# A change to a kernel

A Trainium2 kernel in raw Bass. Each change is traced through the code before it is run; then its result is given, and at the end why.

## The inputs

The reference program's inputs, by name, type and shape:

~~~text
L0_attn_x: float32 [1, 1024, 256]
L0_attn_wq: float32 [256, 2048]
L0_attn_w_down: float32 [256, 128]
L0_attn_w_up: float32 [128, 4096]
L0_attn_wo: float32 [2048, 256]
L0_ffn_router_w: float32 [64, 256]
L0_ffn_w1: float32 [64, 96, 256]
L0_ffn_v1: float32 [64, 96, 256]
L0_ffn_w2: float32 [64, 96, 256]
L0_c: float32 [1, 256]
L0_wmod: float32 [256, 1536]
L1_attn_ln_gamma: float32 [256]
L1_attn_ln_beta: float32 [256]
L1_attn_expand: float32 [1088, 256]
L1_attn_project: float32 [256, 512]
L1_attn_pos_mult: float32 []
L1_ffn_gate_w: float32 [8, 256]
L1_ffn_expert_wg: float32 [8, 352, 256]
L1_ffn_expert_wd: float32 [8, 256, 176]
L1_ffn_shared_wg: float32 [704, 256]
L1_ffn_shared_wd: float32 [256, 352]
L1_c: float32 [1, 256]
L1_wmod: float32 [256, 1536]
~~~

## The kernel

This version passes the check below. Parts that the changes do not touch are left out, as marked.

~~~python
from contextlib import ExitStack
import concourse.bass as bass
from concourse import mybir
F32 = mybir.dt.float32
F32R = mybir.dt.float32r
BF16 = mybir.dt.bfloat16
ALU = mybir.AluOpType
ACT = mybir.ActivationFunctionType
AX = mybir.AxisListType.X
P = 128
T = 1024
NT = T // P
D = 256
KD = D // P
# ... lines 15 to 20 stand in the diff
NSB = SLOTS // P
EPB = P // C0
QK1, EXP1 = D // 8, 2 * D
E1, K1, I1 = 8, 2, 176
SI1 = 2 * I1
def wait_pos(eng, sem, count):
    if not isinstance(count, int) or count > 0:
        eng.wait_ge(sem, count)
def modulation(nc, sb, src, cst, modv, x_res, load_sem):
    with ExitStack() as ctx:
        c_col = ctx.enter_context(nc.sbuf_tensor("c_col", [P, 2, KD], F32))
        s_col = ctx.enter_context(nc.sbuf_tensor("s_col", [P, 2, KD], F32))
        s_wide = ctx.enter_context(nc.sbuf_tensor("s_wide", [P, 2, KD, P], F32))
        wmod = ctx.enter_context(nc.sbuf_tensor("wmod", [P, 2, KD, 6 * D], F32))
        gneg = ctx.enter_context(nc.sbuf_tensor("gneg", [P, 2, 2, D], F32))
        gsign = ctx.enter_context(nc.sbuf_tensor("gsign", [P, 2, 2, D], F32))
        ps = [ctx.enter_context(nc.psum_tensor(f"mod_ps{i}", [P, 512], F32)) for i in range(6)]
        c_loaded, wmod_loaded, const_loaded = (nc.alloc_semaphore(n) for n in ("c_loaded", "wmod_loaded", "const_loaded"))
        silu_done, wide_done, mod_ready, mod_copied, gate_step = (
            nc.alloc_semaphore(n) for n in ("silu_done", "wide_done", "mod_ready", "mod_copied", "gate_step"))
        with nc.Block() as block:
            @block.sync
            def _(sp):
                for l in range(2):
                    sp.dma_start(c_col[:, l, :], src[f"L{l}_c"].rearrange("o (k p) -> p (o k)", p=P),
                                 allow_slow_non_contiguous=True).then_inc(c_loaded, 16)
                for l in range(2):
                    sp.dma_start(wmod[:, l], src[f"L{l}_wmod"].rearrange("(k p) n -> p k n", p=P)).then_inc(wmod_loaded, 16)
                sp.dma_start(x_res[:], src["L0_attn_x"].rearrange("o (n p) d -> p (o n) d", p=P)).then_inc(load_sem, 16)
                for dst, name in cst:
                    sp.dma_start(dst, src[name]).then_inc(const_loaded, 16)
                sp.wait_ge(load_sem, 16)
                sp.wait_ge(const_loaded, 16 * len(cst))
            @block.scalar
            def _(act):
                act.wait_ge(c_loaded, 32)
                act.activation(s_col[:], c_col[:], ACT.Silu).then_inc(silu_done, 1)
            @block.tensor
            def _(pe):
                pe.wait_ge(wmod_loaded, 32)
                pe.wait_ge(wide_done, 4)
                for l in range(2):
                    for n in range(3):
                        for k in range(KD):
                            mm = pe.matmul(ps[3 * l + n][:], s_wide[:, l, k, :], wmod[:, l, k, n * 512:(n + 1) * 512],
                                           start=(k == 0), stop=(k == KD - 1))
                        mm.then_inc(mod_ready, 1)
            @block.vector
            def _(dve):
                dve.wait_ge(silu_done, 1)
                for l in range(2):
                    for k in range(KD):
                        dve.tensor_copy(s_wide[:, l, k, :], s_col[:, l, k:k + 1].to_broadcast([P, P])).then_inc(wide_done, 1)
                for l in range(2):
                    for n in range(3):
                        dve.wait_ge(mod_ready, 3 * l + n + 1)
                        dve.tensor_copy(modv[:, l, n * 512:(n + 1) * 512], ps[3 * l + n][:]).then_inc(mod_copied, 1)
                dve.wait_ge(mod_copied, 6)
                m = modv[:].rearrange("p l (a b d) -> p l a b d", a=2, b=3)
                dve.tensor_scalar(m[:, :, :, 1, :], m[:, :, :, 1, :], 1.0, None, ALU.add).then_inc(gate_step, 1)
                dve.tensor_scalar(gneg[:], m[:, :, :, 2, :], -1.0, 0.25, ALU.mult, ALU.max).then_inc(gate_step, 1)
                dve.tensor_scalar(gsign[:], m[:, :, :, 2, :], 0.0, 2.0, ALU.is_ge, ALU.mult).then_inc(gate_step, 1)
# ... lines 83 to 86 left out
                for l in range(2):
                    dve.scalar_tensor_tensor(m[:, l, :, 2, :], gsign[:, l], -1.0, gneg[:, l], ALU.add, ALU.mult).then_inc(gate_step, 1)
                dve.wait_ge(gate_step, 7)
def norm_tiles(nc, tag, x, scale, shift, h, hT, ident, eps_col):
    with ExitStack() as ctx:
# ... lines 92 to 96 left out
        ps = [ctx.enter_context(nc.psum_tensor(f"{tag}_ps{i}", [P, 512], F32)) for i in range(4)]
# ... lines 98 to 100 left out
        with nc.Block() as block:
            @block.vector
            def _(dve):
                for t in range(NT):
                    dve.bn_stats(stats[:, t, :], x[:, t, :]).then_inc(stats_done, 1)
                for t in range(NT):
                    dve.wait_ge(stats_done, t + 1)
                    dve.bn_aggr(mv[:, t, :], stats[:, t, :]).then_inc(mv_done, 1)
                dve.wait_ge(mv_done, NT)
                for t in range(NT):
                    dve.scalar_tensor_tensor(z[:, t, :], x[:, t, :], mv[:, t, 0:1], scale, ALU.subtract, ALU.mult).then_inc(z_done, 1)
                    if t == 1:
                        dve.wait_ge(std_done, 1)
                        dve.reciprocal(rstd[:], std[:]).then_inc(rstd_done, 1)
                dve.wait_ge(rstd_done, 1)
                for t in range(NT):
                    dve.wait_ge(z_done, t + 1)
                    dve.scalar_tensor_tensor(h[:, t, :], z[:, t, :], rstd[:, t:t + 1], shift, ALU.mult, ALU.add).then_inc(h_done, 1)
            @block.scalar
            def _(act):
                act.wait_ge(mv_done, NT)
                act.activation(std[:], mv[:, :, 1], ACT.Sqrt, bias=eps_col[:]).then_inc(std_done, 1)
                if hT is not None:
                    for t in range(NT):
                        act.wait_ge(turned, t + 1)
                        act.activation(hT[:, :, t * P:(t + 1) * P], ps[t % 4][:, 0:KD * P].rearrange("p (k c) -> p k c", k=KD),
                                       ACT.Copy).then_inc(copied, 1)
            @block.tensor
            def _(pe):
                if hT is not None:
                    for t in range(NT):
                        pe.wait_ge(h_done, t + 1)
                        if t >= 4:
                            pe.wait_ge(copied, t - 3)
                        for k in range(KD):
                            mm = pe.transpose(ps[t % 4][:, k * P:(k + 1) * P], h[:, t, k * P:(k + 1) * P], ident[:])
                        mm.then_inc(turned, 1)
def latent(nc, src, hT, ckvT, w_down):
    with ExitStack() as ctx:
        ps = [ctx.enter_context(nc.psum_tensor(f"lat_ps{i}", [P, 512], F32)) for i in range(2)]
        lat_ready, lat_copied = nc.alloc_semaphore("lat_ready"), nc.alloc_semaphore("lat_copied")
        with nc.Block() as block:
            @block.tensor
            def _(pe):
                for c in range(2):
                    for k in range(KD):
                        mm = pe.matmul(ps[c][:], w_down[:, k, :], hT[:, k, c * 512:(c + 1) * 512], start=(k == 0), stop=(k == KD - 1))
                    mm.then_inc(lat_ready, 1)
            @block.vector
            def _(dve):
                for c in range(2):
                    dve.wait_ge(lat_ready, c + 1)
                    dve.tensor_copy(ckvT[:, c * 512:(c + 1) * 512], ps[c][:]).then_inc(lat_copied, 1)
def attention0(nc, src, hT, ckvT, outT, rope, ident, ident_b, mask_b):
    with ExitStack() as ctx:
        def sb(name, shape, dt=F32):
            return ctx.enter_context(nc.sbuf_tensor(name, shape, dt))
        def ps(name):
            return ctx.enter_context(nc.psum_tensor(name, [P, 512], F32))
        w_q = [sb(f"w_q{b}", [P, KD, DH]) for b in range(2)]
        w_kv = [sb(f"w_kv{b}", [P, 2 * DH]) for b in range(2)]
        qkT = [sb(f"qkT{b}", [P, 2, T]) for b in range(2)]
# ... lines 163 to 169 stand in the diff
        s_ps = [ctx.enter_context(nc.psum_tensor(f"s_ps{b}", [P, 2, 512], F32)) for b in range(2)]
        t_ps, o_ps, pj_ps = [ps("t_ps0"), ps("t_ps1")], ps("o_ps"), ps("pj_ps")
        def sem(n):
            return nc.alloc_semaphore("a0_" + n)
        w_ready = [sem("w_ready0"), sem("w_ready1")]
        proj_done, ab_done, v_done, rope_done, qk_turned, qk_copied = (
            sem(n) for n in ("proj_done", "ab_done", "v_done", "rope_done", "qk_turned", "qk_copied"))
        s_ready, max_done, exp_done, recip_done, norm_done = (
            sem(n) for n in ("s_ready", "max_done", "exp_done", "recip_done", "norm_done"))
        t_ready = [sem("t_ready0"), sem("t_ready1")]
        t_copied = [sem("t_copied0"), sem("t_copied1")]
        pv_done, o_copied, pool_steps = sem("pv_done"), sem("o_copied"), sem("pool_steps")
        wq_d = src["wq_split"].rearrange("(k p) n -> p k n", p=P)
        wkv_d = src["L0_attn_w_up"]
        def scores_view(slot, i):
            w = (i + 1) * P
            if w <= 512:
                return s_ps[slot][:, 0:1, 0:w], [(0, 0, w)]
            return s_ps[slot][:, 0:2, 0:w // 2], [(0, 0, w // 2), (1, w // 2, w)]
        def steps(eng, step):
            for i in range(NT):
                step(0, i, 0)
            with eng.Fori(0, (H - 2) // 2) as pair:
                for u in (1, 2):
                    for i in range(NT):
# ... lines 195 to 201 stand in the diff
                h, i, u = h - 1, i + NT, 1 - u
            if i >= NT:
                h, i, u = h + 1, i - NT, 1 - u
            return h, i, u, h * NT + i
        def real(h):
            return not isinstance(h, int) or 0 <= h < H
        with nc.Block() as block:
            @block.sync
            def _(sp):
                def load(h, b):
                    wait_pos(sp, proj_done, NT * (h - 1))
                    sp.dma_start(w_q[b][:], wq_d[:, :, bass.ds(h * DH, DH)]).then_inc(w_ready[b], 16)
                    sp.dma_start(w_kv[b][:], wkv_d[:, bass.ds(h * 2 * DH, 2 * DH)]).then_inc(w_ready[b], 16)
                load(0, 0)
                load(1, 1)
                with sp.Fori(1, H // 2) as pair:
                    for b in range(2):
                        load(2 * pair + b, b)
# ... lines 220 to 245 stand in the diff
                        _, parts = scores_view(i % 2, i)
                        d0 = i * P
                        for bank, lo, hi in parts:
                            last = hi == (i + 1) * P
                            if last:
                                pe.matmul(s_ps[i % 2][:, bank, d0 - lo:d0 - lo + P], ident_b[:], mask_b[:],
                                          start=True, stop=False, skip_group_check=True)
                            mm = pe.matmul(s_ps[i % 2][:, bank, 0:hi - lo], qkT[u][:, 0, i * P:(i + 1) * P],
                                           qkT[u][:, 1, lo:hi], start=not last, stop=True, skip_group_check=True)
                        mm.then_inc(s_ready, 1)
                    if real(hp):
                        pe.wait_ge(norm_done, g - 1)
# ... lines 258 to 268 stand in the diff
                        pe.wait_ge(t_copied[0], g - 1)
# ... lines 270 to 282 stand in the diff
            def _(dve):
                def rope_products(i, n, b):
                    dve.wait_ge(proj_done, n + 1)
                    wait_pos(dve, rope_done, n - 1)
                    x = pj_ps[:, 0:2 * DH].rearrange("p (a d) -> p a d", a=2)
                    half = DH // 2
                    dve.tensor_tensor(rope_a[b][:], x, rope[:, 0, i], ALU.mult)
                    dve.tensor_tensor(rope_b[b][:, :, 0:half], x[:, :, half:DH], rope[:, 1, i, :, 0:half], ALU.mult)
                    dve.tensor_tensor(rope_b[b][:, :, half:DH], x[:, :, 0:half], rope[:, 1, i, :, half:DH],
                                      ALU.mult).then_inc(ab_done, 1)
# ... lines 293 to 299 stand in the diff
                                          negate=True).then_inc(max_done, 1)
                    if real(hp):
                        dve.wait_ge(t_ready[0], g - 1)
                        wait_pos(dve, pv_done, g - 3)
                        w = min(tp + 1, 4)
                        dve.tensor_copy(probsT[tp % 2][:, 0:w, :], t_ps[0][:, 0:w * P].rearrange("p (a c) -> p a c", a=w))\
# ... lines 306 to 317 stand in the diff
            @block.scalar
# ... lines 319 to 325 stand in the diff
                    act.activation(v_sb[u][:, i, :], pj_ps[:, 2 * DH:3 * DH], ACT.Copy).then_inc(v_done, 1)
# ... lines 327 to 336 stand in the diff
                        out = probs[i % 4][:, 0:(i + 1) * P].rearrange("p (a c) -> p a c", a=len(parts))
                        act.activation(out, view, ACT.Exp, bias=nmax[:, i % 4:i % 4 + 1],
                                       accum_out=rowsum[:, i % 4:i % 4 + 1]).then_inc(exp_done, 1)
                    if real(hp) and tp >= 4:
                        act.wait_ge(t_ready[1], hp * 4 + tp - 3)
                        wait_pos(act, pv_done, g - 3)
# ... lines 343 to 373 stand in the diff
        wo = ctx.enter_context(nc.sbuf_tensor("wo", [P, H, D], F32))
        part = [ctx.enter_context(nc.sbuf_tensor(f"wo_part{i}", [P, D], F32)) for i in range(2)]
        ps = [ctx.enter_context(nc.psum_tensor(f"wo_ps{i}", [P, 512], F32)) for i in range(2)]
        wo_loaded, y_ready, gated, added = (nc.alloc_semaphore(n) for n in ("wo_loaded", "wo_ready", "wo_gated", "wo_added"))
        with nc.Block() as block:
            @block.sync
            def _(sp):
                sp.dma_start(wo[:], src["L0_attn_wo"].rearrange("(h p) d -> p h d", p=P)).then_inc(wo_loaded, 16)
            @block.tensor
            def _(pe):
                pe.wait_ge(wo_loaded, 16)
                for t in range(NT):
                    if t >= 2:
                        pe.wait_ge(gated, t - 1)
                    for h in range(H):
                        mm = pe.matmul(ps[t % 2][:, 0:D], outT[:, h, t * P:(t + 1) * P], wo[:, h, :], start=(h == 0), stop=(h == H - 1))
                    mm.then_inc(y_ready, 1)
            @block.vector
            def _(dve):
                for t in range(NT):
                    dve.wait_ge(y_ready, t + 1)
                    dve.tensor_tensor(part[t % 2][:], ps[t % 2][:, 0:D], gate, ALU.mult).then_inc(gated, 1)
                    dve.wait_ge(gated, t + 1)
                    dve.tensor_tensor(x_res[:, t, :], x_res[:, t, :], part[t % 2][:], ALU.add).then_inc(added, 1)
def route0(nc, src, h, hT, hw_hi, hw_lo, onehot, posT, ident):
    with ExitStack() as ctx:
        def sb(name, shape, dt=F32):
            return ctx.enter_context(nc.sbuf_tensor(name, shape, dt))
        def sem(n):
            return nc.alloc_semaphore("r0_" + n)
        rw = sb("rw", [P, KD, E0])
        ones_b, before_b = sb("ones_b", [P, P], BF16), sb("before_b", [P, P], BF16)
        slot_c = sb("slot_c", [P, C0])
        nmax, total, inv = sb("r_nmax", [P, NT]), sb("r_total", [P, NT]), sb("r_inv", [P, NT])
        shifted, ex, marked = sb("r_shifted", [P, NT, E0]), sb("r_ex", [P, NT, E0]), sb("r_marked", [P, NT, E0])
        top = sb("r_top", [P, NT, K0])
        chosen, chosen_b = sb("r_chosen", [P, NT, E0]), sb("r_chosen_b", [P, NT, E0], BF16)
        off, place = sb("r_off", [P, NT, E0]), sb("r_place", [P, NT, E0])
        wts = sb("r_wts", [P, NT, E0])
        ps = [ctx.enter_context(nc.psum_tensor(f"r_ps{i}", [P, 512], F32)) for i in range(4)]
        loaded, logits_ready, shifted_done, exp_done, step_done, chosen_done, pos_ready, place_done, turned, split_hi = (
            sem(n) for n in ("loaded", "logits_ready", "shifted_done", "exp_done", "step_done", "chosen_done", "pos_ready",
                             "place_done", "turned", "split_hi"))
        logits = ps[0][:].rearrange("p (n e) -> p n e", n=NT)
        pos = ps[1][:].rearrange("p (n e) -> p n e", n=NT)
        with nc.Block() as block:
            @block.sync
            def _(sp):
                sp.dma_start(rw[:], src["router_t"]).then_inc(loaded, 16)
                sp.dma_start(ones_b[:], src["ones_b"]).then_inc(loaded, 16)
                sp.dma_start(before_b[:], src["before_b"]).then_inc(loaded, 16)
                sp.dma_start(slot_c[:], src["slot_c"]).then_inc(loaded, 16)
            @block.tensor
            def _(pe):
                pe.wait_ge(loaded, 64)
                for n in range(NT):
                    for k in range(KD):
# ... lines 431 to 439 left out
                for n in range(NT):
                    mm = pe.transpose(ps[2 + n // 4][0:E0, (n % 4) * P:(n % 4 + 1) * P], place[:, n, :], ident[:])
# ... lines 442 to 444 left out
            def _(act):
                act.wait_ge(shifted_done, 1)
                act.activation(ex[:], shifted[:], ACT.Exp).then_inc(exp_done, 1)
# ... lines 448 to 454 left out
            def _(dve):
# ... lines 456 to 462 left out
                dve.tensor_tensor(shifted[:], logits, nmax[:].unsqueeze(2).to_broadcast([P, NT, E0]), ALU.add).then_inc(shifted_done, 1)
                dve.wait_ge(exp_done, 1)
# ... lines 465 to 472 left out
                after(dve.tensor_tensor(wts[:], ex[:], chosen[:], ALU.mult))
                after(dve.tensor_reduce(total[:], wts[:], AX, ALU.add))
                after(dve.reciprocal(inv[:], total[:]))
                after(dve.tensor_tensor(wts[:], wts[:], inv[:].unsqueeze(2).to_broadcast([P, NT, E0]), ALU.mult))
                after(dve.tensor_scalar(off[:], chosen[:], -100.0, 100.0, ALU.mult, ALU.add))
                dve.wait_ge(pos_ready, 1)
                after(dve.tensor_tensor(off[:], off[:], pos, ALU.add))
                after(dve.tensor_scalar(place[:], off[:], 200.0, None, ALU.min))
                dve.sem_inc(place_done, 1)
# ... lines 482 to 492 left out
def gather0(nc, src, hw_hi, hw_lo, onehot, xgT, wg):
    with ExitStack() as ctx:
        own = ctx.enter_context(nc.sbuf_tensor("own_b", [P, SLOTS], BF16))
        ps = [ctx.enter_context(nc.psum_tensor(f"g_ps{i}", [P, 512], F32)) for i in range(4)]
        own_loaded, g_ready, g_copied = (nc.alloc_semaphore(n) for n in ("own_loaded", "g_ready", "g_copied"))
        groups = [(s, k) for s in range(SLOTS // 512) for k in range(KD + 1)]
        with nc.Block() as block:
# ... lines 500 to 513 left out
            def _(dve):
                dve.wait_ge(own_loaded, 16)
                for q, (s, k) in enumerate(groups):
# ... lines 517 to 520 left out
                    else:
                        dve.tensor_tensor(wg[:, cols], ps[q % 4][:], own[:, cols], ALU.mult).then_inc(g_copied, 1)
def experts0(nc, src, xgT, wg, posT, gate, x_res):
    with ExitStack() as ctx:
        def sb(name, shape, dt=F32):
            return ctx.enter_context(nc.sbuf_tensor(name, shape, dt))
# ... lines 527 to 555 left out
        def real(b):
            return not isinstance(b, int) or 0 <= b < NSB
        with nc.Block() as block:
# ... lines 559 to 573 left out
            def _(pe):
# ... lines 575 to 578 left out
                def step(b, u):
                    if real(b):
# ... lines 581 to 592 left out
                    if real(b - 1):
# ... lines 594 to 599 left out
                    if real(b - 2):
# ... lines 601 to 612 left out
            def _(act):
                def step(b, u):
                    if real(b):
# ... lines 616 to 618 left out
                    if real(b - 1):
# ... lines 620 to 624 left out
            def _(dve):
                def step(b, u):
                    if real(b):
                        dve.wait_ge(sil_done, b + 1)
                        dve.tensor_tensor(act_v[u % 2][:], sil[u % 2][:], up_ps[0:F0, P:2 * P], ALU.mult).then_inc(act_v_done, 1)
                        dve.wait_ge(act_v_done, b + 1)
                        wait_pos(dve, y_ready, b - 1)
                        dve.tensor_tensor(act_w[u % 2][:], act_v[u % 2][:], up_ps[0:F0, 2 * P:3 * P], ALU.mult).then_inc(act_done, 1)
# ... lines 633 to 637 left out
                    if real(b - 1):
# ... lines 639 to 643 left out
                for t in range(NT):
                    dve.tensor_tensor(part[t % 2][:], sum_ps[:, t // 2, t % 2, :], gate, ALU.mult).then_inc(gated, 1)
                    dve.wait_ge(gated, t + 1)
                    dve.tensor_tensor(x_res[:, t, :], x_res[:, t, :], part[t % 2][:], ALU.add).then_inc(added, 1)
def project1(nc, src, hT, qT, kT, value, catT, bias, mask_b):
    LOC, VAL, PRE = 2 * QK1, 2 * QK1 + EXP1 - D, EXP1
    with ExitStack() as ctx:
        def sb(name, shape, dt=F32):
            return ctx.enter_context(nc.sbuf_tensor(name, shape, dt))
# ... lines 653 to 658 left out
        ps = [ctx.enter_context(nc.psum_tensor(f"p1_ps{i}", [P, 512], F32)) for i in range(8)]
        w_loaded, pos_loaded, pos_abs, pos_ln, pos_step = (sem(n) for n in ("w_loaded", "pos_loaded", "pos_abs", "pos_ln", "pos_step"))
        qk_ready, qk_copied, v_ready, v_gate, v_done, l_ready, l_gate, l_done = (
            sem(n) for n in ("qk_ready", "qk_copied", "v_ready", "v_gate", "v_done", "l_ready", "l_gate", "l_done"))
        with nc.Block() as block:
# ... lines 664 to 669 left out
            def _(pe):
# ... lines 671 to 679 left out
                for t in range(NT):
                    if t >= 2:
                        pe.wait_ge(v_done, t - 1)
# ... lines 683 to 686 left out
                for q in range(4):
                    c, half = q // 2, q % 2
                    pe.wait_ge(qk_copied, 4)
# ... lines 690 to 696 left out
            def _(act):
# ... lines 698 to 701 left out
                for t in range(NT):
                    act.wait_ge(v_ready, t + 1)
                    if t >= 2:
                        act.wait_ge(v_done, t - 1)
# ... lines 706 to 712 left out
            def _(dve):
                dve.wait_ge(pos_loaded, 32)
                dve.scalar_tensor_tensor(pos_e[:, 0:1], pm[:], -1.0, pm[:], ALU.mult, ALU.min).then_inc(pos_abs, 1)
# ... lines 716 to 718 left out
                dve.tensor_tensor(pos_s[:, 1:2], pos_s[:, 0:1], pos_l[:], ALU.add).then_inc(pos_step, 1)
                for j in range(2):
                    for c in range(2):
                        dve.wait_ge(qk_ready, 2 * j + c + 1)
                        dve.tensor_scalar((kT if j else qT)[:, c * 512:(c + 1) * 512], ps[2 * j + c][0:QK1, :],
                                          1.0 if j else QK1 ** -0.5, None, ALU.mult).then_inc(qk_copied, 1)
                dve.wait_ge(pos_step, 2)
                dve.tensor_scalar(bias[:], bias[:], pos_s[:, 1:2], None, ALU.mult).then_inc(pos_step, 1)
                dve.wait_ge(pos_step, 3)
                dve.tensor_tensor(bias[:, T - P:T], bias[:, T - P:T], mask_b[:], ALU.add).then_inc(pos_step, 1)
                for t in range(NT):
                    dve.wait_ge(v_gate, t + 1)
                    dve.tensor_tensor(value[:, t, :], gate_v[t % 2][:], ps[4 + t % 2][:, 0:D], ALU.mult).then_inc(v_done, 1)
                for q in range(4):
                    c, half = q // 2, q % 2
                    dve.wait_ge(l_gate, q + 1)
                    dve.tensor_tensor(catT[:, c, half * 512:(half + 1) * 512], gate_l[q % 2][:], ps[2 * (q % 2)][:],
                                      ALU.mult).then_inc(l_done, 1)
def attend1(nc, src, qT, kT, value, catT, bias, hm, gate, x_res, ident):
    with ExitStack() as ctx:
        def sb(name, shape, dt=F32):
            return ctx.enter_context(nc.sbuf_tensor(name, shape, dt))
# ... lines 741 to 744 left out
        probs = [sb(f"probs1_{i}", [P, T]) for i in range(3)]
        probsT = [sb(f"probs1T{i}", [P, NT, P]) for i in range(2)]
        nmax, rowsum, rinv = sb("nmax1", [P, NT]), sb("rowsum1", [P, NT]), sb("rinv1", [P, NT])
        part = [sb(f"part1_{i}", [P, 2, D]) for i in range(2)]
        s_ps = [ctx.enter_context(nc.psum_tensor(f"s1_ps{b}", [P, 2, 512], F32)) for b in range(2)]
        t_ps = [ctx.enter_context(nc.psum_tensor(f"t1_ps{b}", [P, 512], F32)) for b in range(2)]
        o_ps = ctx.enter_context(nc.psum_tensor("o1_ps", [P, 512], F32))
        y_ps = ctx.enter_context(nc.psum_tensor("y1_ps", [P, 512], F32))
        w_loaded, s_ready, biased, max_done, exp_done, recip_done, norm_done, pv_done, o_copied, y_ready, y_step, added = (
            sem(n) for n in ("w_loaded", "s_ready", "biased", "max_done", "exp_done", "recip_done", "norm_done", "pv_done",
                             "o_copied", "y_ready", "y_step", "added"))
# ... lines 756 to 762 left out
        with nc.Block() as block:
# ... lines 764 to 767 left out
            def _(pe):
                for i in range(NT + 3):
# ... lines 770 to 776 left out
                    if 0 <= p < NT:
                        pe.wait_ge(norm_done, p + 1)
                        for j in range(p // 4 + 1):
                            wait_pos(pe, t_copied[j], p if j == 0 else p - 4)
                            for kb in range(4 * j, min(4 * j + 4, p + 1)):
                                mm = pe.transpose(t_ps[j][:, (kb % 4) * P:(kb % 4 + 1) * P], probs[p % 3][:, kb * P:(kb + 1) * P], ident[:])
                            mm.then_inc(t_ready[j], 1)
                    y = i - 3
                    if 0 <= y < NT:
                        pe.wait_ge(w_loaded, 16)
                        pe.wait_ge(o_copied, y + 1)
# ... lines 788 to 791 left out
                    if 0 <= p < NT:
# ... lines 793 to 795 left out
                        wait_pos(pe, o_copied, p)
                        for v in range(2):
                            for kb in range(p + 1):
                                mm = pe.matmul(o_ps[:, v * P:(v + 1) * P], value[:, kb, v * P:(v + 1) * P], probsT[p % 2][:, kb, :],
                                               start=(kb == 0), stop=(kb == p))
                        mm.then_inc(pv_done, 1)
            @block.vector
            def _(dve):
                for i in range(NT + 3):
                    if i < NT:
                        dve.wait_ge(s_ready, i + 1)
                        wait_pos(dve, exp_done, i - 1)
                        off = (NT - 1 - i) * P
                        dve.tensor_tensor(halves(s_sb[i % 2][:, 0:(i + 1) * P], i), view(i % 2, i),
                                          halves(bias[:, off:off + (i + 1) * P], i), ALU.add).then_inc(biased, 1)
# ... lines 811 to 813 left out
                    if 0 <= p < NT:
                        dve.wait_ge(t_ready[0], p + 1)
                        wait_pos(dve, pv_done, p - 1)
# ... lines 817 to 819 left out
                    if i < NT:
                        dve.wait_ge(exp_done, i + 1)
                        dve.reciprocal(rinv[:, i:i + 1], rowsum[:, i:i + 1]).then_inc(recip_done, 1)
                    y = i - 3
                    if 0 <= y < NT:
                        dve.wait_ge(y_ready, y + 1)
                        dve.tensor_tensor(part[y % 2][:, 0, :], y_ps[:, 0:D], hm[:, y, :], ALU.add).then_inc(y_step, 1)
                        dve.wait_ge(y_step, 2 * y + 1)
                        dve.tensor_tensor(part[y % 2][:, 1, :], part[y % 2][:, 0, :], gate, ALU.mult).then_inc(y_step, 1)
                        dve.wait_ge(y_step, 2 * y + 2)
                        dve.tensor_tensor(x_res[:, y, :], x_res[:, y, :], part[y % 2][:, 1, :], ALU.add).then_inc(added, 1)
                    if 0 <= p < NT:
                        dve.wait_ge(pv_done, p + 1)
                        dve.tensor_copy(catT[:, 2:4, p * P:(p + 1) * P], o_ps[:, 0:2 * P].rearrange("p (a c) -> p a c", a=2))\
                           .then_inc(o_copied, 1)
            @block.scalar
            def _(act):
                for i in range(NT + 2):
                    if i < NT:
                        act.wait_ge(max_done, i + 1)
                        act.activation(probs[i % 3][:, 0:(i + 1) * P], s_sb[i % 2][:, 0:(i + 1) * P], ACT.Exp, bias=nmax[:, i:i + 1],
                                       accum_out=rowsum[:, i:i + 1]).then_inc(exp_done, 1)
                    p = i - 2
                    if p >= 4:
                        act.wait_ge(t_ready[1], p - 3)
                        wait_pos(act, pv_done, p - 1)
# ... lines 846 to 849 left out
            def _(pool):
                for i in range(NT):
                    pool.wait_ge(recip_done, i + 1)
                    p = probs[i % 3][:, 0:(i + 1) * P]
                    pool.tensor_scalar(p, p, rinv[:, i:i + 1], 1.0, ALU.mult, ALU.mult).then_inc(norm_done, 1)
NE1 = E1 + 2
HI1 = I1 // 2
def route1(nc, src, hT, comb, h_hi, h_lo):
    with ExitStack() as ctx:
        def sb(name, shape, dt=F32):
            return ctx.enter_context(nc.sbuf_tensor(name, shape, dt))
# ... lines 861 to 866 left out
        ps = ctx.enter_context(nc.psum_tensor("r1_ps", [P, 512], F32))
        loaded, logits_ready, shifted_done, exp_done, step_done, split_done = (
            nc.alloc_semaphore("r1_" + n) for n in ("loaded", "logits_ready", "shifted_done", "exp_done", "step_done", "split_done"))
# ... lines 870 to 872 left out
        with nc.Block() as block:
# ... lines 874 to 884 left out
            def _(act):
                act.activation(h_hi[:], hT[:], ACT.Copy).then_inc(split_done, 1)
                act.wait_ge(shifted_done, 1)
                act.activation(prob[:], shifted[:], ACT.Exp).then_inc(exp_done, 1)
            @block.vector
            def _(dve):
# ... lines 891 to 899 left out
                dve.tensor_tensor(shifted[:], logits, wide(nmax[:]), ALU.add).then_inc(shifted_done, 1)
                dve.wait_ge(exp_done, 1)
                after(dve.tensor_reduce(total[:], prob[:], AX, ALU.add))
                after(dve.reciprocal(inv[:], total[:]))
                after(dve.tensor_tensor(prob[:], prob[:], wide(inv[:]), ALU.mult))
# ... lines 905 to 910 left out
                dve.tensor_reduce(above_n[:], above[:], AX, ALU.add)
                for n in range(NT):
                    ins = dve.tensor_tensor_scan(rank[:, n, :], one_t[:], equal[:, n, :], 0.0, ALU.mult, ALU.add)
                after(ins)
                after(dve.tensor_tensor(rank[:], rank[:], wide(above_n[:]), ALU.add))
                after(dve.scalar_tensor_tensor(ok[:], rank[:], float(K1), equal[:], ALU.is_le, ALU.mult))
                after(dve.tensor_tensor(ok[:], ok[:], above[:], ALU.add))
                after(dve.tensor_tensor(wts[:], prob[:], ok[:], ALU.mult))
                after(dve.tensor_reduce(wsum[:], wts[:], AX, ALU.add))
                after(dve.tensor_scalar(wsum[:], wsum[:], 1e-20, None, ALU.add))
                after(dve.reciprocal(inv[:], wsum[:]))
                after(dve.tensor_tensor(comb[:, :, 0:E1], wts[:], wide(inv[:]), ALU.mult))
                dve.wait_ge(split_done, 1)
                after(dve.tensor_tensor(h_lo[:], hT[:], h_hi[:], ALU.subtract))
def experts1(nc, src, h_hi, h_lo, comb, gate, x_res):
    with ExitStack() as ctx:
        def sb(name, shape, dt=F32):
            return ctx.enter_context(nc.sbuf_tensor(name, shape, dt))
# ... lines 929 to 943 left out
        acc_zero, pool_steps = sem("acc_zero"), sem("pool_steps")
# ... lines 945 to 952 left out
        def real(e):
            return not isinstance(e, int) or 0 <= e < NE1
        with nc.Block() as block:
# ... lines 956 to 967 left out
            def _(pool):
                def step(e, b):
                    if not real(e):
# ... lines 971 to 973 left out
                    pool.sem_inc(pool_steps, 1)
# ... lines 975 to 981 left out
            def _(pe):
                def step(e, b):
                    if real(e):
# ... lines 985 to 994 left out
                    if real(e - 1):
# ... lines 996 to 1006 left out
            def _(act):
                def step(e, b):
                    if not real(e):
# ... lines 1010 to 1022 left out
            def _(dve):
                def step(e, b):
                    if real(e):
                        for q in range(5):
                            if q < 4:
                                dve.wait_ge(sil_done, 4 * e + q + 1)
                                wait_pos(dve, lo_done, 4 * e + q - 1)
                                dve.tensor_tensor(prod[q % 2][:], sil[q % 2][:], up_ps[q % 2][0:HI1, 1, :], ALU.mult).then_inc(prod_done, 1)
# ... lines 1031 to 1036 left out
                    if real(e - 1):
                        for t in range(NT):
# ... lines 1039 to 1041 left out
                            dve.scalar_tensor_tensor(acc[:, t, :], dn_ps[t % 4][:, 0:D], w, acc[:, t, :], ALU.mult, ALU.add).then_inc(summed, 1)
# ... lines 1043 to 1045 left out
                for t in range(NT):
                    dve.wait_ge(summed, NT * (NE1 - 1) + t + 1)
                    dve.tensor_tensor(acc[:, t, :], acc[:, t, :], gate, ALU.mult).then_inc(last_step, 1)
                dve.wait_ge(last_step, NT)
                dve.tensor_tensor(x_res[:], x_res[:], acc[:], ALU.add).then_inc(last_step, 1)
def rest(nc, src, x_res, row, ident, ident_b, mask_b, eps_col, stop):
    with ExitStack() as ctx:
        def sb(name, shape, dt=F32):
            return ctx.enter_context(nc.sbuf_tensor(name, shape, dt))
        posT, xgT, wg = sb("posT", [P, T], BF16), sb("xgT", [P, KD, SLOTS]), sb("wg", [P, SLOTS])
        with ExitStack() as inner:
# ... lines 1057 to 1059 left out
            with ExitStack() as routing:
                h = routing.enter_context(nc.sbuf_tensor("h1", [P, NT, D], F32))
                hT = routing.enter_context(nc.sbuf_tensor("h1T", [P, KD, T], F32))
                norm_tiles(nc, "ln1", x_res, row(0, 4), row(0, 3), h, hT, ident, eps_col)
                route0(nc, src, h, hT, hw_hi, hw_lo, onehot, posT, ident)
# ... lines 1065 to 1068 left out
    with ExitStack() as ctx:
        def sb(name, shape, dt=F32):
            return ctx.enter_context(nc.sbuf_tensor(name, shape, dt))
# ... lines 1072 to 1082 left out
        norm_tiles(nc, "ln2", x_res, row(1, 1), row(1, 0), hm, None, ident, eps_col)
        norm_tiles(nc, "ln3", hm, rows[:, 0, :], rows[:, 1, :], h, hT, ident, eps_col)
        project1(nc, src, hT, qT, kT, value, catT, bias, mask_b)
        attend1(nc, src, qT, kT, value, catT, bias, hm, row(1, 2), x_res, ident)
    if stop < 4:
        return
    with ExitStack() as ctx:
        def sb(name, shape, dt=F32):
            return ctx.enter_context(nc.sbuf_tensor(name, shape, dt))
        h_hi, h_lo, comb = sb("h3_hi", [P, KD, T], F32R), sb("h3_lo", [P, KD, T], F32R), sb("comb", [P, NT, NE1])
        with nc.sbuf_tensor("h3", [P, NT, D], F32) as h, nc.sbuf_tensor("h3T", [P, KD, T], F32) as hT:
            norm_tiles(nc, "ln4", x_res, row(1, 4), row(1, 3), h, hT, ident, eps_col)
# ... lines 1095 to 1103 left out
def build(nc, src, out, stop=99):
    with ExitStack() as ctx:
        def sb(name, shape, dt=F32):
            return ctx.enter_context(nc.sbuf_tensor(name, shape, dt))
        x_res = sb("x_res", [P, NT, D])
        modv = sb("modv", [P, 2, 6 * D])
        ident, ident_b = sb("ident", [P, P]), sb("ident_b", [P, P], BF16)
# ... lines 1111 to 1115 left out
        consts = [(ident[:], "ident"), (ident_b[:], "ident_b"), (mask_b[:], "mask_b"), (eps_col[:], "eps")]
        with ExitStack() as inner:
            outT = inner.enter_context(nc.sbuf_tensor("outT", [P, H, T], F32))
            with ExitStack() as first:
                rope = first.enter_context(nc.sbuf_tensor("rope", [P, 2, NT, 2, DH], F32))
# ... lines 1121 to 1123 left out
                with nc.sbuf_tensor("h0", [P, NT, D], F32) as h:
                    norm_tiles(nc, "ln0", x_res, row(0, 1), row(0, 0), h, hT, ident, eps_col)
                ckvT = first.enter_context(nc.sbuf_tensor("ckvT", [P, T], F32))
                latent(nc, src, hT, ckvT, w_down)
                attention0(nc, src, hT, ckvT, outT, rope, ident, ident_b, mask_b)
            output0(nc, src, outT, row(0, 2), x_res)
        if stop > 1:
            rest(nc, src, x_res, row, ident, ident_b, mask_b, eps_col, stop)
        store(nc, x_res, out)
def laid_out(inputs):
# ... lines 1134 to 1136 left out
    wq = a["L0_attn_wq"].reshape(D, H, DH // 2, 2).transpose(0, 1, 3, 2).reshape(D, H * DH)
    wup = a["L0_attn_w_up"].reshape(P, H, 2, DH)
    wk = wup[:, :, 0].reshape(P, H, DH // 2, 2).transpose(0, 1, 3, 2).reshape(P, H, 1, DH)
    wup = np.concatenate([wk, wup[:, :, 1:]], axis=2).reshape(P, H * 2 * DH)
    inv_freq = (1.0 / 10000.0 ** (np.arange(0, DH, 2, dtype=f32) / f32(DH))).astype(f32)
# ... lines 1142 to 1144 left out
    table = np.stack([table * f32(DH ** -0.5), table], axis=2)
    table = table.reshape(2, NT, P, 2, DH).transpose(2, 0, 1, 3, 4)
    upper = np.arange(P)[None, :] > np.arange(P)[:, None]
    bf = np.dtype("bfloat16")
    out = {
# ... lines 1150 to 1152 left out
        "rope": table, "ident": np.eye(P, dtype=f32), "ident_b": np.eye(P).astype(bf),
# ... lines 1154 to 1191 left out
~~~

## The check

Each version is built for the chip and then run in the instruction-level simulator with its race detector on. The run must end, and the outputs must be finite and agree with the reference within bounds. A version can fail by a data race, a semaphore race, a deadlock, NaN or inf, wrong values, a read of memory that it has not written, or a refusal by the build. The simulator fills memory that was never written with NaN and refuses most reads of bytes that still belong to an earlier tile.

## Change 1, to the kernel above

~~~diff
--- before.py
+++ after.py
@@ -15,6 +15,7 @@
 H = 16
 DH = 128
 LAG = 6
+QLAG = 2
 EPS = 1e-5
 E0, K0, F0, C0 = 64, 8, 96, 32
 SLOTS = E0 * C0
@@ -163,7 +164,7 @@
         v_sb = [sb(f"v_sb{b}", [P, NT, DH]) for b in range(2)]
         rope_a = [sb(f"rope_a{b}", [P, 2, DH]) for b in range(2)]
         rope_b = [sb(f"rope_b{b}", [P, 2, DH]) for b in range(2)]
-        rope_r = [sb(f"rope_r{b}", [P, 2, DH]) for b in range(2)]
+        rope_r = [sb(f"rope_r{b}", [P, 2, DH]) for b in range(4)]
         probs = [sb(f"probs{b}", [P, T]) for b in range(4)]
         probsT = [sb(f"probsT{b}", [P, NT, P]) for b in range(2)]
         nmax, rowsum, rinv = sb("nmax", [P, 4]), sb("rowsum", [P, 4]), sb("rinv", [P, 4])
@@ -195,7 +196,7 @@
                         step(2 * pair + u, i, u % 2)
             for i in range(NT):
                 step(H - 1, i, (H - 1) % 2)
-            for i in range(2):
+            for i in range(3):
                 step(H, i, H % 2)
         def at(h, i, u):
             if i < 0:
@@ -220,26 +221,25 @@
             @block.tensor
             def _(pe):
                 def project(h, i, u, n):
-                    wait_pos(pe, qk_copied, n)
+                    wait_pos(pe, v_done, n)
                     pe.wait_ge(w_ready[u], 16 * h + 32 - 16 * u)
                     for k in range(KD):
                         pe.matmul(pj_ps[:, 0:DH], hT[:, k, i * P:(i + 1) * P], w_q[u][:, k, :],
                                   start=(k == 0), stop=(k == KD - 1))
                     pe.matmul(pj_ps[:, DH:3 * DH], ckvT[:, i * P:(i + 1) * P], w_kv[u][:],
                               start=False, stop=True, skip_group_check=True).then_inc(proj_done, 1)
-                def turn_qk(n, b):
+                def turn_qk(n, b, g):
                     pe.wait_ge(rope_done, n + 1)
-                    pe.wait_ge(v_done, n + 1)
+                    wait_pos(pe, o_copied, g - 2)
+                    wait_pos(pe, qk_copied, n)
                     for j in range(2):
-                        mm = pe.transpose(pj_ps[:, j * P:(j + 1) * P], rope_r[b][:, j, :], ident[:])
+                        mm = pe.transpose(o_ps[:, (2 + j) * P:(3 + j) * P], rope_r[b][:, j, :], ident[:])
                     mm.then_inc(qk_turned, 1)
                 def step(h, i, u):
                     g = h * NT + i
                     hn, tn, un, n = at(h, i + LAG, u)
                     hp, tp, up, _ = at(h, i - 2, u)
-                    hl = at(h, i + LAG - 1, u)[0]
-                    if real(hl):
-                        turn_qk(n - 1, (i + 1) % 2)
+                    hl = at(h, i + LAG - QLAG, u)[0]
                     if real(h):
                         pe.wait_ge(qk_copied, g + 1)
                         wait_pos(pe, exp_done, g - 1)
@@ -258,11 +258,12 @@
                         for j in range(tp // 4 + 1):
                             before = g - 2 if j == 0 else hp * 4 + tp - 4
                             wait_pos(pe, t_copied[j], before)
-                            blocks = range(4 * j, min(4 * j + 4, tp + 1))
-                            for kb in blocks:
+                            for kb in range(4 * j, min(4 * j + 4, tp + 1)):
                                 mm = pe.transpose(t_ps[j][:, (kb % 4) * P:(kb % 4 + 1) * P],
                                                   probs[tp % 4][:, kb * P:(kb + 1) * P], ident[:])
                             mm.then_inc(t_ready[j], 1)
+                    if real(hl):
+                        turn_qk(n - QLAG, (i + LAG - QLAG) % 4, g)
                     if real(hn):
                         project(hn, tn, un, n)
                     if real(hp):
@@ -270,13 +271,15 @@
                         if tp >= 4:
                             pe.wait_ge(t_copied[1], hp * 4 + tp - 3)
                         wait_pos(pe, o_copied, g - 2)
+                        if real(hl):
+                            pe.wait_ge(qk_copied, n - QLAG + 1)
                         for kb in range(tp + 1):
                             mm = pe.matmul(o_ps[:, 0:P], v_sb[up][:, kb, :], probsT[tp % 2][:, kb, :],
                                            start=(kb == 0), stop=(kb == tp))
                         mm.then_inc(pv_done, 1)
                 for n in range(LAG):
-                    if n:
-                        turn_qk(n - 1, (n - 1) % 2)
+                    if n >= QLAG:
+                        turn_qk(n - QLAG, (n - QLAG) % 4, 0)
                     project(0, n, 0, n)
                 steps(pe, step)
             @block.vector
@@ -293,7 +296,15 @@
                 def step(h, i, u):
                     g = h * NT + i
                     hn, tn, un, n = at(h, i + LAG, u)
+                    h1, t1, _, _ = at(h, i - 1, u)
                     hp, tp, up, _ = at(h, i - 2, u)
+                    ho, to, _, _ = at(h, i - 3, u)
+                    if real(ho):
+                        dve.wait_ge(pv_done, g - 2)
+                        dve.tensor_copy(outT[:, ho, to * P:(to + 1) * P], o_ps[:, 0:P]).then_inc(o_copied, 1)
+                    if real(h1):
+                        dve.wait_ge(exp_done, g)
+                        dve.reciprocal(rinv[:, t1 % 4:t1 % 4 + 1], rowsum[:, t1 % 4:t1 % 4 + 1]).then_inc(recip_done, 1)
                     if real(h):
                         dve.wait_ge(s_ready, g + 1)
                         dve.tensor_reduce(nmax[:, i % 4:i % 4 + 1], scores_view(i % 2, i)[0], mybir.AxisListType.XY, ALU.max,
@@ -306,12 +317,6 @@
                            .then_inc(t_copied[0], 1)
                     if real(hn):
                         rope_products(tn, n, i % 2)
-                    if real(h):
-                        dve.wait_ge(exp_done, g + 1)
-                        dve.reciprocal(rinv[:, i % 4:i % 4 + 1], rowsum[:, i % 4:i % 4 + 1]).then_inc(recip_done, 1)
-                    if real(hp):
-                        dve.wait_ge(pv_done, g - 1)
-                        dve.tensor_copy(outT[:, hp, tp * P:(tp + 1) * P], o_ps[:, 0:P]).then_inc(o_copied, 1)
                 for n in range(LAG):
                     rope_products(n, n, n % 2)
                 steps(dve, step)
@@ -319,7 +324,7 @@
             def _(act):
                 def copy_qk(i, u, n):
                     act.wait_ge(qk_turned, n + 1)
-                    act.activation(qkT[u][:, :, i * P:(i + 1) * P], pj_ps[:, 0:2 * P].rearrange("p (a c) -> p a c", a=2),
+                    act.activation(qkT[u][:, :, i * P:(i + 1) * P], o_ps[:, 2 * P:4 * P].rearrange("p (a c) -> p a c", a=2),
                                    ACT.Copy).then_inc(qk_copied, 1)
                 def copy_v(i, u, n):
                     act.wait_ge(ab_done, n + 1)
@@ -327,10 +332,8 @@
                 def step(h, i, u):
                     g = h * NT + i
                     hn, tn, un, n = at(h, i + LAG, u)
-                    hl, tl, ul, nl = at(h, i + LAG - 1, u)
+                    hl, tl, ul, nl = at(h, i + LAG - QLAG, u)
                     hp, tp, up, _ = at(h, i - 2, u)
-                    if real(hl):
-                        copy_qk(tl, ul, nl)
                     if real(h):
                         act.wait_ge(max_done, g + 1)
                         view, parts = scores_view(i % 2, i)
@@ -343,31 +346,34 @@
                         w = tp - 3
                         act.activation(probsT[tp % 2][:, 4:4 + w, :], t_ps[1][:, 0:w * P].rearrange("p (a c) -> p a c", a=w),
                                        ACT.Copy).then_inc(t_copied[1], 1)
+                    if real(hl):
+                        copy_qk(tl, ul, nl)
                     if real(hn):
                         copy_v(tn, un, n)
                 for n in range(LAG):
-                    if n:
-                        copy_qk(n - 1, 0, n - 1)
+                    if n >= QLAG:
+                        copy_qk(n - QLAG, 0, n - QLAG)
                     copy_v(n, 0, n)
                 steps(act, step)
             @block.gpsimd
             def _(pool):
-                def rope_sum(n, b):
+                def rope_sum(n, b, r):
                     pool.wait_ge(ab_done, n + 1)
-                    wait_pos(pool, qk_turned, n - 1)
-                    pool.tensor_tensor(rope_r[b][:], rope_a[b][:], rope_b[b][:], ALU.add).then_inc(rope_done, 1)
+                    wait_pos(pool, qk_turned, n - 3)
+                    pool.tensor_tensor(rope_r[r][:], rope_a[b][:], rope_b[b][:], ALU.add).then_inc(rope_done, 1)
                 def step(h, i, u):
                     g = h * NT + i
                     hn, _, _, n = at(h, i + LAG, u)
+                    h1, t1, _, _ = at(h, i - 1, u)
+                    if real(h1):
+                        pool.wait_ge(recip_done, g)
+                        pool.sem_inc(pool_steps, 1)
+                        p = probs[t1 % 4][:, 0:(t1 + 1) * P]
+                        pool.tensor_scalar(p, p, rinv[:, t1 % 4:t1 % 4 + 1], 1.0, ALU.mult, ALU.mult).then_inc(norm_done, 1)
                     if real(hn):
-                        rope_sum(n, i % 2)
-                    if real(h):
-                        pool.wait_ge(recip_done, g + 1)
-                        pool.sem_inc(pool_steps, 1)
-                        p = probs[i % 4][:, 0:(i + 1) * P]
-                        pool.tensor_scalar(p, p, rinv[:, i % 4:i % 4 + 1], 1.0, ALU.mult, ALU.mult).then_inc(norm_done, 1)
+                        rope_sum(n, i % 2, (i + LAG) % 4)
                 for n in range(LAG):
-                    rope_sum(n, n % 2)
+                    rope_sum(n, n % 2, n % 4)
                 steps(pool, step)
 def output0(nc, src, outT, gate, x_res):
     with ExitStack() as ctx:
~~~

### Trace

1. The hunks in order.
   - QLAG = 2 is added.
   - `rope_r` grows from 2 to 4 buffers.
   - The tail of `steps` runs 3 trips instead of 2.
   - PE: `project` waits on `v_done` instead of `qk_copied`. `turn_qk` writes `o_ps` columns 256:512 instead of `pj_ps`, with new waits on `o_copied` and `qk_copied`, and it moves after the probs transposes. PV gains a `qk_copied` wait. The prologue lag becomes 2.
   - DVE: the `outT` copy (now g-3) and the reciprocal (now g-1) move to the head of the step.
   - ACT: `copy_qk` reads `o_ps`, lags by 2 and comes after the `t_ps[1]` copy.
   - Pool: normalisation moves to g-1 and goes before `rope_sum`. The `rope_r` index becomes mod 4 and the wait becomes `qk_turned` n-3.

2. Space. `rope_r` adds 2 × 1 KiB per partition. The large residents near attention0 are x_res 8, modv 12, outT 64, rope 16, hT 8, ckvT 4, qkT 16, v_sb 8, probs 16, probsT 8, rope buffers 12 and weights about 5 KiB. The sum is near 178 KiB of about 208. PSUM is unchanged: s_ps 4 banks, t_ps 2, o_ps 1, pj_ps 1, which is all 8.

3. Indices. In step g, n = g+6, and `turn_qk` takes m = n-2 = g+4 with slot `(i + LAG - QLAG) % 4` = (i+4)%4. Since NT = 8, this equals m%4. Pool writes slot (i+6)%4 = n%4. The prologue turns 0..3 for n = 2..5, and step 0 turns 4. The last turn is m = 127 at g = 123, because `at(15, 4+4)` gives head 16, which is not real. The ACT sequence is identical: 0..3, then g+4. The counts have no gap.

4. Does a `rope_r` slot get overwritten early? `rope_sum(n)` overwrites the data of n-4 and waits for `qk_turned` ≥ n-3, meaning turn n-4 has completed. `rope_a`/`rope_b` still use n%2, with DVE waiting for `rope_done` ≥ n-1. The slots are covered.

5. Does `pj_ps` get rewritten while it is read? `project(n)` waits for `v_done` ≥ n. `copy_v(n-1)` waited for `ab_done` ≥ n, so the DVE products and the ACT read of n-1 are both over. The k=0 matmul has start=True and clears the bank's bits (Trainium skill, "PSUM — Partial Sum Buffer": the clear covers the whole 2 KiB bank on the written quadrants), so the kv matmul with start=False overwrites. The removed transposes are not needed for that clear.

6. Sharing of `o_ps` is the sharp place, since the same page says that two engines on one bank and quadrant collide even at disjoint columns. Take g = 10.
   - PE turn(14) waits for `o_copied` ≥ 8, so PV 0..7 have been copied by DVE (PV(7) at DVE step 10). It also waits for `qk_copied` ≥ 14, so ACT has finished copy 13.
   - ACT copy 14 waits for `qk_turned` ≥ 15. No DVE read is open: the next DVE read is PV(8), in step 11, and waits for `pv_done` ≥ 9.
   - PE PV(8) waits for `o_copied` ≥ 8 and `qk_copied` ≥ 15, so ACT is finished.
   - DVE copies PV(8) at step 11, and turn(15) waits for `o_copied` ≥ 9.
   
   PE, ACT and DVE therefore alternate fully. At g = 0, 1, 2 the `o_copied` wait is skipped, and no PV has preceded those turns. From g = 124 there are no turns, and the PV at 123 waited for `qk_copied` 128. The bank is never shared in time.

7. Do the bits in `o_ps` break the PV sum? The turn comes entirely before PV's kb=0 matmul, and no transpose falls between kb=0 and the last kb. PV's start clears bits but not data, and the transposed columns have already been copied. No partial sum is lost.

8. The removed `v_done` ≥ n+1 wait in `turn_qk`: is the v block of the last row ordered before PV(127)? No later project waits for `v_done` 128. `copy_v(127)` is in ACT step 121. PE scores(127) wait for `qk_copied` ≥ 128, incremented by ACT in step 123. PV(127) at g = 129 also waits for `t_copied[1]` ≥ 15·4+4 = 64, incremented by ACT in step 129. The skill's "TensorE: Matmul & The Clock Gate" calls ACT strict FIFO, and those increments sit on later ACTIVATEs. Other blocks are covered by `project` waiting for `v_done` ≥ g+6. The missing direct wait is replaced.

9. `v_sb` and `qkT` reuse. `copy_v` of head h+1 starts at i = 2 and follows project(n), which PE issues after PV of head h-1's block 7 in step i = 1; matmuls complete in program order. `copy_qk` of head h+1 starts at i = 4, after its turn, long after head h-1's scores. Both hold.

10. Small columns of 4 slots. exp(g+4) overwrites `rowsum` only after `max_done` g+5, behind reciprocal(g) on DVE. max(g+4) overwrites `nmax` after DVE has waited for `exp_done` g+4. reciprocal(g+4) in step g+5 overwrites `rinv` after DVE step g+4 waited for `t_ready[0]` ≥ g+3, which itself followed `norm_done` ≥ g+3. exp(g) into probs[g%4] follows `max_done` g+1; DVE step g-1 had waited for `t_ready[0]` g-2, which puts every transpose of row g-4 earlier. probsT rewrites still wait for `pv_done` g-3. No slot is reused early.

11. Deadlock, middle step g. PE scores(g) need `qk_copied` g+1 and `exp_done` g-1, both from earlier steps. Its probs transposes need `norm_done` g-1, from Pool step g-1, which needs reciprocal(g-2) in DVE step g-1, which needs exp(g-2). turn(g+4) needs `rope_done` g+5 from Pool step g-2, copy_qk(g+3) from ACT step g-1, and the DVE head copy of step g, whose `pv_done` g-2 is from PE step g-1. project(g+6) needs copy_v(g+5) from ACT step g-1. PV(g-2) needs the DVE and ACT copies of step g and copy_qk(g+4). ACT reaches that after exp(g), which follows scores(g) and max(g) on DVE, and after `t_ready[1]`; those scores and the transposes behind `t_ready[1]` are issued earlier in PE step g. No cycle appears.

12. Prologue: turn(0) precedes project(2), and ACT at n = 2 waits for `qk_turned` 1 before copy_v(2). project(2) needs only `v_done` 2. Pool's rope_sum(4) needs `qk_turned` 1. All can proceed.

13. Tail: step(16,0) has reciprocal and norm of 127, PV(126) and copy 125. Step(16,1) has `norm_done` ≥ 128, met by Pool step(16,0), then PV(127). Step(16,2) has only DVE copy 127 with `pv_done` ≥ 128. All 128 blocks of `outT` are written. Inside the Fori, h runs over 1..14, so the neighbours h-1 and h+1 are valid heads.

14. Legality. Pool touches only SBUF, each DVE or ACT operand in `o_ps` is a plain fp32 read, and the transposes write 128 columns each within one bank. The riskiest new access is the ACT read of `o_ps` columns 256:512 beside PV and the DVE copy; it is closed by `o_copied` ≥ g-2 before the turn and `pe.wait_ge(qk_copied, n - QLAG + 1)` before PV. The forecast is that the version should pass.

Verdict before the run: it passes the check (chance of passing: 90 in 100).

### Result

The version passed the check.

## Why change 1 passed

A near version failed with a data race:

~~~text
PsumBankConflict: PSUM bank conflict (core 0): PE WRITE(o_ps) and the earlier Activation READ(o_ps) both use PSUM bank 6, partitions 0-31, and nothing orders them: the earlier instruction is Activation instruction #19 and engine PE is only synchronized with Activation instructions through #18.
Prior Instruction I-1974 : ACT Activation wait:S[a0_qk_turned]>=4 out=[dt.float32@qkT0_set+384:[[2048, 128], [1024, 2], [1, 128]]] in=[dt.float32@o_ps_set+256:[[512, 128], [1, 256]], 0, 1, 0] func=ActivationFunctionType.Copy  update:S[a0_qk_copied]++1
[cut]
~~~

From that version to this one:

~~~diff
--- before.py
+++ after.py
@@ -232,4 +232,5 @@
                     pe.wait_ge(rope_done, n + 1)
                     wait_pos(pe, o_copied, g - 2)
+                    wait_pos(pe, qk_copied, n)
                     for j in range(2):
                         mm = pe.transpose(o_ps[:, (2 + j) * P:(3 + j) * P], rope_r[b][:, j, :], ident[:])
@@ -279,5 +280,4 @@
                 for n in range(LAG):
                     if n >= QLAG:
-                        wait_pos(pe, qk_copied, n - QLAG)
                         turn_qk(n - QLAG, (n - QLAG) % 4, 0)
                     project(0, n, 0, n)
~~~

The sharpest place is bank sharing in `o_ps`: PE transposes into columns 256:512, ACT copies them out, and PV and the DVE copy use columns 0:128. The deciding rule is that two engines must not use one PSUM bank and quadrant at the same time, even at disjoint columns. It is stated by the Trainium skill's PSUM page, and the message agrees.

`wait_pos(pe, qk_copied, n)` inside `turn_qk` orders every transpose pair after the previous ACT copy. `pe.wait_ge(qk_copied, n - QLAG + 1)` orders PV after the current copy, and the `o_copied` wait orders PE after the DVE read.

The near version waited for `qk_copied` directly before a turn only in the prologue, the last time for 3 before turn 3. In step 0, turn 4 then had only `rope_done` 5 and the earlier scores wait, `qk_copied` 1. The message names an ACT read waiting on `a0_qk_turned` >= 4 and writing `qkT0_set+384`, which is copy 3. The PE write is likely turn 4. Its `project(6)`, whose `v_done` wait would cover copy 3, comes after the turn. By the code, turns 5 and 6 were equally open (not run); from step 3 the previous PV's wait covers them. The moved wait asks for 4 before turn 4.

On a chip. No chip run of this version is shown, and a pass in the simulator leaves that open.

The trace in hindsight. The forecast was right. Step 6 decided it: it names `qk_copied` ≥ 14 before turn 14, `qk_turned` ≥ 15 before ACT copy 14 and `qk_copied` ≥ 15 before PV(8), which close both directions between PE and ACT. It works at g = 10 and treats g = 0, 1, 2 only for PV and `o_copied`; the turn after copy 3 was not walked, though the same line covers it.

Step 2 is false at "rope buffers 12": eight buffers of 1 KiB make 8 KiB, so its printed items sum to 173 KiB, and the space conclusion stands.

The pass settles, for the simulator, the doubts over space, deadlock and slot reuse. Only step 2 rested in part on left-out lines: the allocations of `hT` and of the `w_down` weights are not printed, and their sizes follow only from how they are used.

To carry over. When transposes move into a PSUM bank that other engines read, check that each write waits for the previous read of that bank, and test this at the handover from prologue to first steps, where waits placed later in the step have not yet run.
